# A change to a kernel

A Trainium2 kernel in raw Bass. Each change is traced through the code before it is run; then its result is given, and at the end why.

## The inputs

From the reference program:

~~~python
kernel_name = 'mk_prb_d1_jaxref_r4_a33c2a'
~~~

The reference program's inputs, by name, type and shape:

~~~text
L0_attn_x: float32 [4, 2048, 256]
L0_attn_wq1: float32 [128, 128]
L0_attn_bq1: float32 [128]
L0_attn_wk1: float32 [128, 128]
L0_attn_bk1: float32 [128]
L0_attn_wv1: float32 [128, 128]
L0_attn_bv1: float32 [128]
L0_attn_wo1: float32 [128, 128]
L0_attn_bo1: float32 [128]
L0_attn_wq2: float32 [128, 128]
L0_attn_bq2: float32 [128]
L0_attn_wk2: float32 [128, 128]
L0_attn_bk2: float32 [128]
L0_attn_wv2: float32 [128, 128]
L0_attn_bv2: float32 [128]
L0_attn_wo2: float32 [128, 128]
L0_attn_bo2: float32 [128]
L0_attn_g1: float32 [128]
L0_attn_be1: float32 [128]
L0_attn_g2: float32 [128]
L0_attn_be2: float32 [128]
L0_attn_w_ff1: float32 [1024, 256]
L0_attn_b_ff1: float32 [1024]
L0_attn_w_ff2: float32 [256, 1024]
L0_attn_b_ff2: float32 [256]
L0_attn_g_ff: float32 [256]
L0_attn_be_ff: float32 [256]
L0_ffn_W1: float32 [256, 1024]
L0_ffn_b1: float32 [1024]
L0_ffn_W2: float32 [1024, 256]
L0_ffn_b2: float32 [256]
~~~

## The kernel

This version passes the check below. Parts that the changes do not touch are left out, as marked.

~~~python
import numpy as np
import concourse.bass as bass
from concourse import mybir
from contextlib import ExitStack, contextmanager
B, S, D = 4, 2048, 256
DH = D // 2
HEADS, DK = 8, 16
FF = 1024
EPS = 1e-5
ALPHA, BETA = 0.1, 0.1
P = 128
TILES = S // P
CHUNK = 512
CHUNKS = S // CHUNK
CT = CHUNK // P
GROUPS = 2
GH = HEADS // GROUPS
ROW = P // GH
HB = FF // P
SLOT = 1024
SUM_LIMIT = 1e30
GROW = 64.0
K_PART = [0, 0, 1]
# ... lines 24 to 27 left out
PAIRS = HEADS // 2
# ... lines 29 to 40 left out
SAMPLE = 16
MAX_TILES = SLOT // (HEADS * SAMPLE)
MAX_USES = {"sample": TILES * HEADS * SAMPLE // SLOT, "all": HEADS * TILES * 2}
# ... lines 44 to 50 left out
HALF_TOK = HT * P
HALVES = TILES // HT
X_GROW, Y_GROW, W_GROW = 8.0, 4.0, 64.0
# ... lines 54 to 61 left out
class Semaphores:
    def __init__(self, new):
# ... lines 64 to 66 left out
        self.work_made = new("work_made")
        self.work_read = new("work_read")
# ... lines 69 to 73 left out
        self.k_out = new("k_out")
# ... lines 75 to 95 left out
        self.yt_made = new("yt_made")
        self.yt_saved = new("yt_saved")
        self.ff_read = new("ff_read")
        self.back_in = new("back_in")
        self.o_ready = new("o_ready")
        self.stored = new("stored")
        self.step = new("dve_steps")
class Steps:
    def __init__(self, eng, sem):
        self.eng, self.sem, self.base, self.n = eng, sem, 0, 0
# ... lines 106 to 108 left out
    def settle(self, wait=None):
        (wait or self.eng.wait_ge)(*(() if wait is None else (self.eng,)), self.sem, self.base + self.n)
    @contextmanager
    def over(self, times, per):
        base, n = self.base, self.n
        with self.eng.Fori(0, times) as i:
            self.base = base + i * per
            yield i
# ... lines 117 to 123 stand in the diff
        for a in range(2):
            k = self.take(2)
            if a == 1:
                self.branch[0]["turn"] = self.take(1)
# ... lines 128 to 134 stand in the diff
        self.n += k
        return self.n - k
def build(nc, x, packed, w_ff, w_ffn, out):
# ... lines 138 to 141 left out
    with ctx:
# ... lines 143 to 158 left out
        wo = c("wo").rearrange("p (a g n) -> p a g n", a=2, g=GROUPS)
        ident = c("ident")
# ... lines 161 to 167 left out
        slot = [ctx.enter_context(nc.psum_tensor(f"slot{i}", [P, SLOT], f32)) for i in range(4)]
        def sem(name):
            return ctx.enter_context(nc.semaphore(name))
# ... lines 171 to 175 left out
        def hold(eng, semaphore, value):
            eng.wait_ge(semaphore, value)
            eng.sem_inc(held, 1)
# ... lines 179 to 187 left out
        def fast_programs():
# ... lines 189 to 193 left out
            k_st = sb("k_st", [P, PAIRS, S], f16)
            q_st = sb("q_st", [P, PAIRS, S], f16)
            wf_parts = sb("wf_parts", [P, 2, 4 * SLOT], f16)
            w_parts = sb("w_parts", [P, 2, 4 * SLOT], f16)
            att = sb("att", [P, 2, CHUNK])
# ... lines 199 to 206 left out
            negmax = sb("negmax", [P, HEADS, TILES])
# ... lines 208 to 219 left out
            w1_hi, w1_lo = (w_parts[:, i, 0:2 * FF].rearrange("p (k n) -> p k n", k=2) for i in range(2))
            w2_hi, w2_lo = (w_parts[:, i, 2 * FF:4 * FF].rearrange("p (m n) -> p m n", m=HB) for i in range(2))
# ... lines 222 to 228 stand in the diff
            yt_parts = area[:, 0:SLOT].bitcast(f16).rearrange("p (i n) -> p i n", i=2)
            yt_hi, yt_lo = yt_parts[:, 0], yt_parts[:, 1]
# ... lines 231 to 234 left out
            k_parts = p_half[:, 0:PARTS * S].rearrange("p (i s) -> p i s", i=PARTS)
# ... lines 236 to 242 stand in the diff
            work_made = sem("work_made")
            work_read = sem("work_read")
# ... lines 245 to 249 left out
            k_out = sem("k_out")
# ... lines 251 to 254 left out
            stack_in = [sem(f"stack_in_{g}") for g in range(GROUPS)]
            k_first_in = [sem(f"k_first_in_{g}") for g in range(GROUPS)]
# ... lines 257 to 272 left out
            wf_split = sem("wf_split")
            raw_in = sem("raw_in")
            w_split = sem("w_split")
# ... lines 276 to 284 left out
            yt_made = sem("yt_made")
            yt_rounded = sem("yt_rounded")
            yt_saved = sem("yt_saved")
            ff_read = sem("ff_read")
            back_in = sem("back_in")
            o_ready = sem("o_ready")
# ... lines 291 to 296 left out
            def fill(eng, a, g, stack, parts, which, landed):
                pairs = slice(GH // 2 * g, GH // 2 * (g + 1))
                for half in range(2):
                    for r, part in enumerate(parts):
                        src = part_dram[a, which, part, DK * GH * g:DK * GH * (g + 1), :]\
                            .rearrange("(n h d) s -> h d n s", h=2, d=DK)[half]
                        at = HALF * half + DK * r
                        eng.dma_start(stack[at:at + DK, pairs, :], src).then_inc(landed[g], 16)
                    if which:
                        at = HALF * half + STACK
                        eng.dma_start(stack[at:at + 2, pairs, :], m_dram[a, :, GH * g + half:GH * (g + 1):2, :])\
                            .then_inc(landed[g], 16)
            def sync_program(sp):
# ... lines 310 to 312 left out
                def prologue(b):
                    for a in range(2):
                        br = 2 * b + a
# ... lines 316 to 327 stand in the diff
                    sp.dma_start(second[:, i % 2], src).then_inc(second_in[i % 2], 16)
# ... lines 329 to 358 left out
                sp.sem_inc(stored, 16)
                sp.sem_inc(second_out, 32)
                load_x(0)
                sp.dma_start(con[:, :], packed).then_inc(consts_in, 16)
                sp.dma_start(w_raw, w_ffn).then_inc(raw_in, 16)
                sp.dma_start(wf_raw, w_ff).then_inc(wf_in, 16)
                sp.wait_ge(ones_made, 1)
                for pair in range(PAIRS):
                    for half in range(2):
                        at = HALF * half + STACK
                        sp.dma_start(k_st[at:at + 2, pair, :], k_ones).then_inc(ones_out, 16)
# ... lines 370 to 372 left out
            def pool_program(pool):
                def spilled(br):
                    hold(pool, k_out, 16 * (br + 1) + 16)
                    hold(pool, q_out, 16 * (br + 1) + 16)
# ... lines 377 to 389 stand in the diff
                    for g in range(GROUPS):
                        hold(pool, pv_done, TILES * (UNITS2 * b + CHUNKS * (g + 1)) + 2)
                        fill(pool, 1, g, k_st, K_PART, 0, stack_in)
                        fill(pool, 1, g, q_st, Q_PART, 1, stack_in)
                def first_y(b, cc):
                    n = CHUNKS * b + cc
                    y4 = resid[:, CT * cc:CT * (cc + 1), :]
                    pool.wait_ge(y_normal, n + 1)
                    pool.tensor_tensor(y4, y4, rows("gamma", CT), ALU.mult).then_inc(y_scaled, 1)
                    pool.wait_ge(y_scaled, n + 1)
                    pool.tensor_tensor(y4, y4, rows("beta", CT), ALU.add).then_inc(y_ready, 1)
                def nets(b):
                    for cc in range(CHUNKS):
                        for m in range(HB):
# ... lines 404 to 426 stand in the diff
                pool.memset(k_ones, GROW * GROW).then_inc(ones_made, 1)
# ... lines 428 to 430 left out
                pool.tensor_scalar(b1_grown[:, :], c("b1"), X_GROW * W_GROW, None, ALU.mult).then_inc(bias_grown, 1)
                pool.tensor_scalar(bf_grown[:, :], c("b_ff1"), Y_GROW * W_GROW, None, ALU.mult).then_inc(bias_grown, 1)
# ... lines 433 to 439 stand in the diff
                    for j in range(4):
                        k, tok = j // 2, slice((j % 2) * SLOT, (j % 2 + 1) * SLOT)
                        if k == 0:
                            copy(j, xt[0][:, tok])
                        act.wait_ge(work_made, b * order.uses + j + 1)
                        act.activation(xt_hi[:, k, tok], slot[j][:, :], ACT.Identity, scale=X_GROW).then_inc(act_saved, 1)
                    for a in range(2):
                        br = 2 * b + a
                        at = order.branch[a]
                        for which, (parts, first) in enumerate(((k_parts, at["k"]), (q_parts, at["q"]))):
# ... lines 450 to 452 left out
                            act.wait_ge(q_out if which else k_out, 16 * (br + 1))
                            for i in range(2):
                                act.wait_ge(work_made, b * order.uses + first + i + 1)
                                act.activation(parts[:, 0, i * SLOT:(i + 1) * SLOT], slot[(first + i) % 4][:, :], ACT.Identity,
                                               bias=bqk[:, 2 * a + which:2 * a + which + 1]).then_inc(first_part, 1)
# ... lines 458 to 463 stand in the diff
                                     lambda flat: flat.rearrange("p (t n) -> p t n", t=8)).then_inc(act_saved, 1)
                def first(b):
                    act.wait_ge(raw_in, 16)
# ... lines 467 to 472 stand in the diff
                def attention(b):
                    for n in range(UNITS2 * STEPS):
                        act.wait_ge(scores_made, UNITS2 * STEPS * b + n + 1)
# ... lines 476 to 486 stand in the diff
                        for m in range(HB):
                            bank = slot[m // 2 % 2][:, (m % 2) * CHUNK:(m % 2 + 1) * CHUNK]
                            act.wait_ge(hid_made, HB * n + m + 1)
                            act.wait_ge(hid_ready, HB * n + m + 1)
# ... lines 491 to 507 stand in the diff
                act.sem_inc(q_out, 16)
                act.wait_ge(consts_in, 16)
                batches(act, first, middle, last)
            def vector_program(dve):
# ... lines 512 to 573 left out
                def add_projection(b, n):
# ... lines 575 to 582 left out
                    dve.tensor_tensor(part, side.rearrange("p (t n) -> p t n", t=CT), part, ALU.add).then_inc(out_read, 1)
                def hidden_half(b, i, k):
                    n = HB * (HALVES * b + i) + k
                    bank = side[:, (k % 2) * HALF_TOK:(k % 2 + 1) * HALF_TOK]
                    dve.wait_ge(hid2_made, n + 1)
                    dve.tensor_scalar(hid_one[:, :], bank, b1_grown[:, k:k + 1], 0.0, ALU.add, ALU.max).then_inc(hid2_read, 1)
# ... lines 589 to 591 left out
                    dve.tensor_tensor(hid_lo[:, k, :], hid_one[:, :], hid_hi[:, k, :], ALU.subtract).then_inc(hid2_ready, 1)
# ... lines 593 to 602 left out
                def first_y(b, cc):
                    n = CHUNKS * b + cc
# ... lines 605 to 614 stand in the diff
                    dve.wait_ge(stored, 16 * (n + 1))
                    dve.wait_ge(net_done, n + 2)
# ... lines 617 to 623 stand in the diff
                    step(dve.tensor_tensor(o4, o4, rows("gamma_ff", CT), ALU.mult))
                    step.settle()
                    dve.wait_ge(back_in, 16 * (n + 1))
                    dve.tensor_tensor(o4, o4, x4, ALU.add).then_inc(o_ready, 1)
                    dve.wait_ge(o_ready, n + 2)
                def prologue(b, before=None):
                    w0 = b * order.uses
                    def made(j):
                        dve.wait_ge(work_made, w0 + j + 1)
                    def pass_on(use):
                        dve.wait_ge(act_saved, ACT_USES * b + use + 1)
                        dve.sem_inc(work_read, 1)
                    def low_part(j):
                        k, tok = j // 2, slice((j % 2) * SLOT, (j % 2 + 1) * SLOT)
                        dve.wait_ge(act_saved, ACT_USES * b + j + 1)
                        dve.scalar_tensor_tensor(xt_lo[:, k, tok], slot[j][:, :], X_GROW, xt_hi[:, k, tok], ALU.mult, ALU.subtract)\
                            .then_inc(work_read, 1)
                    def turn(a):
                        place = order.branch[a]["turn"]
                        made(place)
                        src = slot[place % 4][:, 0:P]
                        if a == 1 or not isinstance(b, int):
                            dve.wait_ge(m_out, 16 * (2 * b + a))
                        step(dve.tensor_scalar(negmax_t[:, 0, :], src, GROW ** -2, None, ALU.mult))
                        step.settle()
                        dve.scalar_tensor_tensor(negmax_t[:, 1, :], src, GROW ** -2, negmax_t[:, 0, :], ALU.mult, ALU.subtract)\
                            .then_inc(negmax_parts, 1)
                        dve.wait_ge(negmax_parts, 2 * b + a + 1)
                        dve.sem_inc(work_read, 1)
# ... lines 653 to 664 left out
                    for a in range(2):
                        br = 2 * b + a
# ... lines 667 to 670 left out
                        def split(which, parts, first, halves=range(2)):
                            for i in halves:
                                lo, hi = i * SLOT, (i + 1) * SLOT
                                dve.wait_ge(first_part, 4 * br + 2 * which + i + 1)
                                dve.scalar_tensor_tensor(parts[:, 1, lo:hi], slot[(first + i) % 4][:, :], bqk[:, 2 * a + which:2 * a + which + 1],
                                                         parts[:, 0, lo:hi], ALU.add, ALU.subtract).then_inc(parts_ready, 1)
                                dve.wait_ge(parts_ready, 4 * br + 2 * which + i + 1)
                                dve.sem_inc(work_read, 1)
# ... lines 679 to 684 left out
                        dve.tensor_tensor(k_diag[:, :, :], k_parts[:, 0:1, 0:S:S // SAMPLE].broadcast_to([P, HEADS, SAMPLE]),
                                          c("own").rearrange("p (h n) -> p h n", n=1).broadcast_to([P, HEADS, SAMPLE]),
                                          ALU.mult).then_inc(diag_ready, 1)
# ... lines 688 to 693 stand in the diff
                                pass_on(ACT_HOLT + i)
                        split(1, q_parts, at["q"])
                        for i in range(2):
                            pass_on(ACT_VALUES[a] + i)
# ... lines 698 to 703 stand in the diff
                                              slot[(at["max"] + i) % 4][:, :].rearrange("p (t h k) -> p t h k", h=HEADS, k=SAMPLE),
                                              AX.X, ALU.max, negate=True).then_inc(work_read, 1)
# ... lines 706 to 718 left out
                def attention(b, next_norm):
                    for n in range(UNITS2):
# ... lines 721 to 742 left out
                        else:
# ... lines 744 to 757 left out
                            if not next_norm and n in NORM_UNITS:
                                i_ = NORM_UNITS.index(n)
                                lo = i_ % 2 * 2 * FF
                                weights_fine(((4 + i_, (w_parts, wf_parts)[i_ // 2][:, 0, lo:lo + 2 * FF],
                                               (W1_LIMIT, W2_LIMIT, WF1_LIMIT, W2_LIMIT)[i_]),))
                            if n in Y_UNITS:
# ... lines 764 to 775 stand in the diff
                    prologue(b + 1, b)
                    nets(b)
                def last(b):
# ... lines 779 to 781 left out
                    invert(0)
# ... lines 783 to 794 stand in the diff
                dve.wait_ge(consts_in, 16)
                dve.tensor_scalar(c("wqk"), c("wqk"), GROW, None, ALU.mult).then_inc(grown, 1)
                dve.tensor_scalar(c("bqk"), c("bqk"), GROW, None, ALU.mult).then_inc(grown, 1)
                dve.wait_ge(grown, 2)
# ... lines 799 to 807 stand in the diff
                last(B - 1)
# ... lines 809 to 812 left out
                dve.tensor_reduce(least[:, :], slot[0][0:1, 0:P], AX.X, ALU.min).then_inc(added, 1)
# ... lines 814 to 819 stand in the diff
                    pe.wait_ge(att_ready, u + 1)
                    if n == UNITS2 - 1:
                        pe.wait_ge(net2_read, HT * HALVES * (b + 1))
                    elif n % 2:
                        pe.wait_ge(hid2_read, HB * (HALVES * b + i) + 4)
# ... lines 825 to 831 stand in the diff
                    if k == 4 and i > 0:
                        pe.wait_ge(out_read, UNITS2 * b + 2 * i)
                    elif k > 0:
                        pe.wait_ge(hid2_read, HB * h + k)
                    elif i > 0:
                        pe.wait_ge(net2_read, HT * h)
                    bank = side[:, (k % 2) * HALF_TOK:(k % 2 + 1) * HALF_TOK]
# ... lines 839 to 845 stand in the diff
                    t, first = k // 4, 2 * (k % 4)
                    if k == 0:
                        pe.wait_ge(hid2_read, HB * (h + 1))
                    if k == 4:
                        pe.wait_ge(out_read, UNITS2 * b + 2 * i + 1)
                    for m in (first, first + 1):
# ... lines 852 to 861 stand in the diff
                        pe.wait_ge(work_read, w0 + j + 1)
                    def transpose8(j, src):
# ... lines 864 to 874 stand in the diff
                        if j == 3 and before is not None:
                            out_projection(before, UNITS2 - 1)
                            pe.wait_ge(out_read, UNITS2 * b)
                        transpose8(j, lambda t: xn[:, 8 * (j % 2) + t, (j // 2) * DH:(j // 2 + 1) * DH])
                    for a in range(2):
                        br = 2 * b + a
                        at = order.branch[a]
                        def project(which, first):
                            for i in range(2):
# ... lines 884 to 887 left out
                                mm.then_inc(work_made, 1)
# ... lines 889 to 895 stand in the diff
                                bank = slot[j % 4][:, (k % 2) * CHUNK:(k % 2 + 1) * CHUNK]
                                if k == 0:
                                    free(at["state"])
# ... lines 899 to 901 left out
                                if k == 1:
                                    pe.sem_inc(work_made, 1)
# ... lines 904 to 913 left out
                                if k % 2:
                                    mm.then_inc(work_made, 1)
                        project(1, at["q"])
                        for i in range(2):
                            free(at["v"] + i)
                            for t in range(8):
                                tok = 8 * i + t
                                mm = pe.matmul(slot[(at["v"] + i) % 4][:, t * P:(t + 1) * P], xt[a][:, tok * P:(tok + 1) * P], wv[:, a, :],
                                               start=True, stop=True)
                            mm.then_inc(work_made, 1)
                        if a == 0:
# ... lines 925 to 930 stand in the diff
                            free(at["max"] + i)
                            for t in range(MAX_TILES):
                                tok = slice((MAX_TILES * i + t) * P, (MAX_TILES * i + t + 1) * P)
                                cols = slice(t * HEADS * SAMPLE, (t + 1) * HEADS * SAMPLE)
# ... lines 935 to 943 stand in the diff
                        if kt == 0 and c_ == 0:
                            hold(pe, stack_in[g], 16 * ((K_LOADS + 2 * Q_LOADS) * b + (Q_LOADS, K_LOADS + 2 * Q_LOADS)[a]))
                            if a == 0:
                                hold(pe, k_first_in[g], 16 * K_LOADS * (b + 1))
# ... lines 948 to 953 stand in the diff
                                               q_st[rows_, pair, c_ * CHUNK:(c_ + 1) * CHUNK], start=True, stop=True)
                            mm.then_inc(scores_made, 1)
                    scores(0, 0)
                    for unit, (a, g, c_) in enumerate(UNIT_LIST):
                        u = UNITS2 * b + unit
                        net_kts = FIRST_NET_KTS if unit == 0 else NET_KTS
                        for kt in range(TILES):
# ... lines 961 to 964 left out
                            if kt in net_kts:
                                (second_out_part if unit % 2 else second_hidden)(b, unit // 2, net_kts.index(kt))
                            if kt == PROJECTION_KT and unit > 0:
# ... lines 968 to 973 stand in the diff
                                mm = pe.matmul(o_bank[ROW * j:ROW * j + DK + 1, :], v_sb[:, a, kt, GH * g + j, :],
# ... lines 975 to 999 stand in the diff
                                    mm = pe.matmul(slot[m // 2 % 2][:, (m % 2) * CHUNK:(m % 2 + 1) * CHUNK], w[:, k, m * P:(m + 1) * P],
                                                   src[:, k * CHUNK:(k + 1) * CHUNK], start=(r + k == 0), stop=(r == 2 and k == 1))
# ... lines 1002 to 1008 stand in the diff
                                for r, (src, w) in enumerate(((h_hi, wf2_hi), (h_hi, wf2_lo), (h_lo, wf2_hi))):
                                    mm = pe.matmul(bank[:, t * D:(t + 1) * D], src[:, m, t * P:(t + 1) * P], w[:, m, :],
                                                   start=(m == 0 and r == 0), stop=(m == HB - 1 and r == 2))
                        mm.then_inc(net_done, 1)
# ... lines 1013 to 1028 stand in the diff
                pe.wait_ge(consts_in, 16)
                batches(pe, first, middle, last)
                pe.wait_ge(added, 2)
                pe.transpose(slot[0][0:1, 0:P], all_fine[:, :], ident).then_inc(checked, 1)
            return sync_program, pool_program, scalar_program, vector_program, tensor_program
        def general_programs():
# ... lines 1035 to 1043 left out
            att = xt
# ... lines 1045 to 1048 left out
            k_st = nc.alloc_sbuf_tensor_at("k_st_all", [P, PAIRS, S], f32r, offset=stacks_at)
            q_st = nc.alloc_sbuf_tensor_at("q_st_all", [P, PAIRS, S], f32r, offset=stacks_at + PAIRS * S * 4)
            scratch = over("scratch_all", [P, SLOT])
            negmax = over("negmax_all", [P, HEADS, TILES])
# ... lines 1053 to 1062 left out
            def raw(ap):
# ... lines 1064 to 1066 left out
            nets = stacks[:, 0].rearrange("p h s -> p (h s)")
# ... lines 1068 to 1084 left out
            order = Order(MAX_USES["all"])
# ... lines 1086 to 1095 left out
            def sync_program(sp):
# ... lines 1097 to 1101 left out
                def prologue(b):
                    for a in range(2):
                        br = 2 * b + a
                        for which, (parts, out) in enumerate(((k_parts, s.k_out), (q_parts, s.q_out))):
                            hold(sp, s.parts_ready, 4 * br + 2 * which + 2)
                            sp.dma_start(part_dram[a, which].rearrange("i p s -> p i s"), raw(parts)).then_inc(out, 16)
                        hold(sp, s.negmax_parts, br + 1)
                        sp.dma_start(m_dram[a].rearrange("i h (t n) -> (h t) i n", t=TILES), raw(negmax_t)).then_inc(s.m_out, 16)
# ... lines 1110 to 1142 left out
            def pool_program(pool):
# ... lines 1144 to 1150 left out
                def fill(a, g, stack, parts, which):
                    pairs = slice(GH // 2 * g, GH // 2 * (g + 1))
                    for half in range(2):
                        for r, part in enumerate(parts):
                            src = part_dram[a, which, part, DK * GH * g:DK * GH * (g + 1), :]\
                                .rearrange("(n h d) s -> h d n s", h=2, d=DK)[half]
                            at = HALF * half + DK * r
                            pool.dma_start(raw(stack[at:at + DK, pairs, :]), src).then_inc(s.stack_in[g], 16)
                        at = HALF * half + STACK
                        src = m_dram[a, :, GH * g + half:GH * (g + 1):2, :] if which else ones_dram[:, 0:GH // 2, :]
                        pool.dma_start(raw(stack[at:at + 2, pairs, :]), src).then_inc(s.stack_in[g], 16)
# ... lines 1162 to 1170 left out
                def prologue(b):
                    first_q(b)
                    fill_k(0, 0)
                    for cc in range(CHUNKS):
                        second_net(b, cc)
                    fill_k(0, 1)
                    fill_q(0, 1)
                    residual(b)
# ... lines 1179 to 1313 left out
                    def turn(a):
                        place = order.branch[a]["turn"]
                        made(place)
                        src = slot[place % 4][:, 0:P]
                        if a == 1 or not isinstance(b, int):
                            dve.wait_ge(s.m_out, 16 * (2 * b + a))
                        step(dve.tensor_scalar(negmax_t[:, 0, :], src, GROW ** -2, None, ALU.mult))
                        step.settle()
                        dve.scalar_tensor_tensor(negmax_t[:, 1, :], src, GROW ** -2, raw(negmax_t[:, 0, :]), ALU.mult, ALU.subtract)\
                            .then_inc(s.negmax_parts, 1)
                        dve.wait_ge(s.negmax_parts, 2 * b + a + 1)
                        dve.sem_inc(s.work_read, 1)
# ... lines 1326 to 1414 left out
                def first_y(b, cc, y4=y4):
                    n = CHUNKS * b + cc
                    srcs = [resid[:, ds(cc * CT + t, 1), a * DH:(a + 1) * DH].rearrange("p t n -> p (t n)")
                            for t in range(CT) for a in range(2)]
                    normalise(srcs, [y4[:, t, a * DH:(a + 1) * DH] for t in range(CT) for a in range(2)])
                    step(dve.tensor_tensor(y4, y4, rows("gamma", CT), ALU.mult))
                    step.settle()
                    dve.tensor_tensor(y4, y4, rows("beta", CT), ALU.add).then_inc(s.y_ready, 1)
                    dve.wait_ge(s.y_ready, n + 2)
# ... lines 1424 to 1481 left out
                    def free(j):
                        pe.wait_ge(s.work_read, w0 + j + 1)
# ... lines 1484 to 1487 left out
                    def turn(a):
                        at = order.branch[a]
                        pe.wait_ge(s.work_read, w0 + at["max"] + MAX_USES["all"] + 4)
                        free(at["turn"])
                        pe.transpose(slot[at["turn"] % 4][:, 0:P], negmax[:, :, :].rearrange("p h t -> p (h t)"), ident).then_inc(s.work_made, 1)
# ... lines 1493 to 1589 left out
                def transpose_y(n, y, bank, read):
                    pe.wait_ge(s.y_ready, n + 2)
                    pe.wait_ge(s.ff_read, read)
                    for k in range(2):
                        for t in range(CT):
                            mm = pe.transpose(bank[:, k * CHUNK + t * P:k * CHUNK + (t + 1) * P], y[:, t, k * P:(k + 1) * P], ident)
                    mm.then_inc(s.yt_made, 1)
# ... lines 1597 to 1732 left out
    wo = np.zeros((GH, ROW, 2, GROUPS, DH), np.float32)
# ... lines 1734 to 1766 left out
~~~

## The check

Each version is built for the chip and then run in the instruction-level simulator with its race detector on. The run must end, and the outputs must be finite and agree with the reference within bounds. A version can fail by a data race, a semaphore race, a deadlock, NaN or inf, wrong values, a read of memory that it has not written, or a refusal by the build. The simulator fills memory that was never written with NaN and refuses most reads of bytes that still belong to an earlier tile.

## Change 1, to the kernel above

~~~diff
--- before.py
+++ after.py
@@ -117,7 +117,7 @@
             assert self.n == n + per, (self.n - n, per)
         self.base, self.n = base, n + times * per
 class Order:
-    def __init__(self, max_uses):
+    def __init__(self, max_uses, y=False):
         self.n = 0
         self.turn = self.take(4)
         self.branch = []
@@ -128,7 +128,7 @@
             state = self.take(1) if a == 0 else None
             holt = self.take(2) if a == 0 else None
             self.branch.append(dict(k=k, state=state, holt=holt, q=self.take(2), v=self.take(2),
-                                    back=self.take(2) if a == 0 else None,
+                                    back=self.take(2) if a == 0 else None, y=self.take(1) if a and y else None,
                                     max=self.take(max_uses), turn=self.take(1) if a else None))
         self.uses = self.n
     def take(self, k):
@@ -222,7 +222,7 @@
             wf1_hi, wf1_lo = (wf_parts[:, i, 0:2 * FF].rearrange("p (k n) -> p k n", k=2) for i in range(2))
             wf2_hi, wf2_lo = (wf_parts[:, i, 2 * FF:4 * FF].rearrange("p (m n) -> p m n", m=HB) for i in range(2))
             wf_raw = resid[:, :, :].rearrange("p t n -> p (t n)")
-            w_raw = q_st[:, :, :].rearrange("p h s -> p (h s)").bitcast(f32)
+            w_raw = wf_parts[:, :, :].rearrange("p i n -> p (i n)").bitcast(f32)
             hid_flat = hid_parts[:, :, :, :].rearrange("p i m n -> p (i m n)")
             k_ones = hid_flat[0:2, 0:S]
             xt = area[:, 0:S], area[:, S:2 * S]
@@ -236,7 +236,7 @@
             q_parts = p_half[:, PARTS * S:2 * PARTS * S].rearrange("p (i s) -> p i s", i=PARTS)
             h_hi, h_lo = (p_half[:, i * HB * CHUNK:(i + 1) * HB * CHUNK].rearrange("p (m n) -> p m n", m=HB) for i in range(2))
             o_bank, side = slot[3][:, 0:CHUNK], slot[3][:, CHUNK:]
-            order = Order(MAX_USES["sample"])
+            order = Order(MAX_USES["sample"], True)
             x_in = [sem(f"x_in_{cc}") for cc in range(CHUNKS)]
             xn_ready = sem("xn_ready")
             xn_used = sem("xn_used")
@@ -316,12 +316,12 @@
                         for which, (parts, out_sem) in enumerate(((k_parts, k_out), (q_parts, q_out))):
                             hold(sp, parts_ready, 4 * br + 2 * which + 2)
                             sp.dma_start(part_dram[a, which].rearrange("i p s -> p i s"), parts).then_inc(out_sem, 16)
+                        if a == 1:
+                            hold(sp, k_out, 16 * br + 16)
+                            for g in range(GROUPS):
+                                fill(sp, 0, g, k_st, K_PART, 0, k_first_in)
                         hold(sp, negmax_parts, br + 1)
                         sp.dma_start(m_dram[a].rearrange("i h (t n) -> (h t) i n", t=TILES), negmax_t[:, :, :]).then_inc(m_out, 16)
-                        if a == 0:
-                            hold(sp, k_out, 16 * (br + 1) + 16)
-                            for g in range(GROUPS):
-                                fill(sp, 0, g, k_st, K_PART, 0, k_first_in)
                 def load_half(b, i):
                     hold(sp, second_out, 16 * (HALVES * b + max(i, 1) + 1))
                     src = x_v[ds(b, 1), :, HT * i:HT * (i + 1), :].rearrange("b p t d -> p (b t) d")
@@ -377,13 +377,11 @@
                     hold(pool, m_out, 16 * (br + 1))
                 def prologue(b):
                     spilled(2 * b)
-                    if isinstance(b, int):
-                        pool.wait_ge(w_split, 2)
                     for g in range(GROUPS):
                         fill(pool, 0, g, q_st, Q_PART, 1, stack_in)
                 def residual(b):
                     hold(pool, work_read, b * order.uses + order.branch[0]["back"] + 2 + 4)
-                    pool.wait_ge(ff_read, CHUNKS * b + 1)
+                    pool.wait_ge(ff_read, CHUNKS * b + 2)
                     pool.tensor_tensor(resid[:, :, :], xn[:, :, :], rows("bo", TILES), ALU.add).then_inc(xn_used, 1)
                 def refill(b):
                     spilled(2 * b + 1)
@@ -404,23 +402,23 @@
                             n = HB * (CHUNKS * b + cc) + m
                             pool.wait_ge(hid_read, n + 1 + 4)
                             pool.tensor_tensor(h_lo[:, m, :], h_one[:, m % 2, :], h_hi[:, m, :], ALU.subtract).then_inc(hid_ready, 1)
-                        if cc + 2 < CHUNKS:
-                            first_y(b, cc + 2)
+                        if cc == 0:
+                            first_y(b, CHUNKS - 1)
                 def first(b):
                     prologue(b)
                     pool.wait_ge(wf_split, 2)
                     residual(b)
                 def middle(b):
                     refill(b)
-                    first_y(b, 0)
-                    first_y(b, 1)
+                    for cc in range(CHUNKS - 1):
+                        first_y(b, cc)
                     prologue(b + 1)
                     nets(b)
                     residual(b + 1)
                 def last(b):
                     refill(b)
-                    first_y(b, 0)
-                    first_y(b, 1)
+                    for cc in range(CHUNKS - 1):
+                        first_y(b, cc)
                     nets(b)
                 pool.sem_inc(y_ready, 1)
                 pool.sem_inc(hid_ready, 2)
@@ -433,7 +431,7 @@
                 pool.wait_ge(ones_out, 16 * HEADS)
                 batches(pool, first, middle, last)
             def scalar_program(act):
-                def prologue(b):
+                def prologue(b, before=None):
                     def copy(use, dst, form=lambda flat: flat):
                         act.wait_ge(work_made, b * order.uses + use + 1)
                         return act.activation(dst, form(slot[use % 4][:, :]), ACT.Identity)
@@ -458,6 +456,9 @@
                         for i in range(2):
                             copy(at["v"] + i, v_sb[:, a, 8 * i:8 * (i + 1), :, 0:DK],
                                  lambda flat: flat.rearrange("p (t h n) -> p t h n", t=8, n=DK)).then_inc(act_saved, 1)
+                        if a == 1 and before is not None:
+                            act.wait_ge(work_made, b * order.uses + at["y"] + 1)
+                            act.activation(yt_hi, slot[at["y"] % 4][:, :], ACT.Identity, scale=Y_GROW).then_inc(yt_rounded, 1)
                         if a == 0:
                             for i in range(2):
                                 copy(at["back"] + i, xn[:, 8 * i:8 * (i + 1), DH:D],
@@ -467,6 +468,7 @@
                     act.activation(w_parts[:, 0], w_raw, ACT.Identity, scale=W_GROW).then_inc(w_split, 1)
                     prologue(b)
                     act.wait_ge(wf_in, 16)
+                    act.wait_ge(w_split, 2)
                     act.activation(wf_parts[:, 0], wf_raw, ACT.Identity, scale=W_GROW).then_inc(wf_split, 1)
                     hold(act, k_out, 16 * 2 * (b + 1) + 16)
                     hold(act, q_out, 16 * 2 * (b + 1) + 16)
@@ -476,11 +478,10 @@
                         if n % 2 == 0:
                             act.wait_ge(pv_done, UNITS2 * TILES * b + n // 2 + 1)
                         act.activation(p_sb[:, n % 4, :], slot[n % 3][:, :], ACT.Exp, scale=0.25 / GROW ** 2).then_inc(exp_done, 1)
-                def round_y(b, cc):
-                    act.wait_ge(yt_made, CHUNKS * b + cc + 1)
+                def round_y(b, cc, ahead):
+                    act.wait_ge(yt_made, (CHUNKS - 1) * b + cc + ahead)
                     act.activation(yt_hi, slot[2 + cc % 2][:, :], ACT.Identity, scale=Y_GROW).then_inc(yt_rounded, 1)
-                def nets(b):
-                    round_y(b, 0)
+                def nets(b, ahead=0):
                     for cc in range(CHUNKS):
                         n = CHUNKS * b + cc
                         act.wait_ge(net_done, n + 1)
@@ -491,17 +492,19 @@
                             act.activation(h_one[:, m % 2, :], bank, ACT.Relu, bias=bf_grown[:, m:m + 1])
                             act.activation(h_hi[:, m, :], bank, ACT.Relu, bias=bf_grown[:, m:m + 1]).then_inc(hid_read, 1)
                         if cc + 1 < CHUNKS:
-                            round_y(b, cc + 1)
+                            round_y(b, cc + 1, ahead)
                 def middle(b):
                     attention(b)
                     act.wait_ge(stored, 16 * (CHUNKS * b + 1))
-                    prologue(b + 1)
+                    prologue(b + 1, b)
                     hold(act, k_out, 16 * 2 * (b + 2) + 16)
                     hold(act, q_out, 16 * 2 * (b + 2) + 16)
                     nets(b)
                 def last(b):
                     attention(b)
-                    nets(b)
+                    act.wait_ge(yt_made, (CHUNKS - 1) * b + 1)
+                    act.activation(yt_hi, slot[2][:, :], ACT.Identity, scale=Y_GROW).then_inc(yt_rounded, 1)
+                    nets(b, 1)
                 act.sem_inc(exp_done, 3)
                 act.sem_inc(hid_read, 4)
                 act.sem_inc(k_out, 16)
@@ -605,10 +608,10 @@
                     dve.wait_ge(out_read, UNITS2 * b + UNITS2 - CHUNKS + cc + 1)
                     normalise([resid[:, CT * cc + t, a * DH:(a + 1) * DH] for t in range(CT) for a in range(2)])
                     dve.sem_inc(y_normal, 1)
-                def low_y(b, cc):
+                def low_y(b, cc, bank):
                     n = CHUNKS * b + cc
                     dve.wait_ge(yt_rounded, n + 1)
-                    dve.scalar_tensor_tensor(yt_lo, slot[2 + cc % 2][:, :], Y_GROW, yt_hi, ALU.mult, ALU.subtract).then_inc(yt_saved, 1)
+                    dve.scalar_tensor_tensor(yt_lo, bank[:, :], Y_GROW, yt_hi, ALU.mult, ALU.subtract).then_inc(yt_saved, 1)
                 def finish(b, cc):
                     n = CHUNKS * b + cc
                     y4 = resid[:, CT * cc:CT * (cc + 1), :]
@@ -617,7 +620,7 @@
                     dve.wait_ge(y_ready, n + 2)
                     dve.scalar_tensor_tensor(o4, slot[2 + cc % 2][:, :].rearrange("p (t n) -> p t n", t=CT), 1.0 / (Y_GROW * W_GROW * W_GROW), y4,
                                              ALU.mult, ALU.add).then_inc(ff_read, 1)
-                    dve.wait_ge(ff_read, n + 2)
+                    dve.wait_ge(ff_read, n + 3)
                     step(dve.tensor_tensor(o4, o4, rows("b_ff2", CT), ALU.add))
                     step.settle()
                     normalise([o4[:, t, :] for t in range(CT)])
@@ -688,6 +691,11 @@
                         if at["holt"] is not None:
                             for k in range(2, CHUNKS):
                                 save_state(k)
+                            if before is not None:
+                                first_y(before, 2)
+                            else:
+                                dve.wait_ge(w_split, 1)
+                                dve.scalar_tensor_tensor(w_parts[:, 1], w_raw, W_GROW, w_parts[:, 0], ALU.mult, ALU.subtract).then_inc(w_split, 1)
                             dve.wait_ge(state_saved, CHUNKS * (b + 1))
                             dve.sem_inc(work_read, 1)
                             for i in range(2):
@@ -698,6 +706,11 @@
                         if a == 0:
                             for i in range(2):
                                 pass_on(ACT_BACK + i)
+                        else:
+                            if before is not None:
+                                low_y(before, 0, slot[at["y"] % 4])
+                                dve.wait_ge(yt_saved, CHUNKS * before + 1)
+                            dve.sem_inc(work_read, 1)
                         for i in range(MAX_USES["sample"]):
                             made(at["max"] + i)
                             dve.tensor_reduce(negmax[:, :, MAX_TILES * i:MAX_TILES * (i + 1)].rearrange("p h t -> p t h"),
@@ -764,12 +777,10 @@
                                 first_y(b, Y_UNITS.index(n))
                             second_tile(b, i, 1)
                 def nets(b):
-                    low_y(b, 0)
+                    first_y(b, CHUNKS - 1)
                     for cc in range(CHUNKS):
-                        if cc + 2 < CHUNKS:
-                            first_y(b, cc + 2)
                         if cc + 1 < CHUNKS:
-                            low_y(b, cc + 1)
+                            low_y(b, cc + 1, slot[2 + (cc + 1) % 2])
                         finish(b, cc)
                 def middle(b):
                     attention(b, True)
@@ -783,12 +794,14 @@
                     invert(1)
                     attended(b, UNITS2 - 1)
                     add_projection(b, UNITS2 - 1)
+                    low_y(b, 0, slot[2])
+                    first_y(b, 2)
                     nets(b)
                     check_sums(b, UNITS2 - 1)
                 dve.sem_inc(work_read, 4)
                 dve.sem_inc(o_read, 1)
-                for semaphore in (ff_read, o_ready):
-                    dve.sem_inc(semaphore, 1)
+                dve.sem_inc(ff_read, 2)
+                dve.sem_inc(o_ready, 1)
                 for q in range(CHUNKS):
                     layer_norm(0, q)
                 first_state(0)
@@ -799,9 +812,8 @@
                 dve.tensor_tensor(c("b2"), c("b2"), c("beta_ff"), ALU.add).then_inc(added, 1)
                 dve.wait_ge(added, 1)
                 prologue(0)
-                for raw, parts, done in ((w_raw, w_parts, w_split), (wf_raw, wf_parts, wf_split)):
-                    dve.wait_ge(done, 1)
-                    dve.scalar_tensor_tensor(parts[:, 1], raw, W_GROW, parts[:, 0], ALU.mult, ALU.subtract).then_inc(done, 1)
+                dve.wait_ge(wf_split, 1)
+                dve.scalar_tensor_tensor(wf_parts[:, 1], wf_raw, W_GROW, wf_parts[:, 0], ALU.mult, ALU.subtract).then_inc(wf_split, 1)
                 dve.wait_ge(bias_grown, 2)
                 with step.over(B - 1, PER_MIDDLE) as b:
                     middle(b)
@@ -814,6 +826,11 @@
                 dve.wait_ge(added, 3)
                 dve.tensor_scalar(again[:, :], least[:, :], 0.5, None, ALU.is_lt).then_inc(flagged, 1)
             def tensor_program(pe):
+                def narrow(out, lhs, rhs, start, stop):
+                    for r in range(P // ROW):
+                        mm = pe.matmul(out[ROW * r:ROW * (r + 1), :], lhs[:, ROW * r:ROW * (r + 1)], rhs, start=start, stop=stop,
+                                       skip_group_check=True)
+                    return mm
                 def out_projection(b, n):
                     a, g, c_ = UNIT_LIST[n]
                     u, i = UNITS2 * b + n, (n + 1) // 2
@@ -825,7 +842,7 @@
                     else:
                         pe.wait_ge(net2_read, HT * (HALVES * b + i) + 1)
                     for t in range(CT):
-                        mm = pe.matmul(side[:, t * P:(t + 1) * P], att[:, n % 2, t * P:(t + 1) * P], wo[:, a, g, :], start=True, stop=True)
+                        mm = narrow(side[:, t * P:(t + 1) * P], att[:, n % 2, t * P:(t + 1) * P], wo[:, a, g, :], True, True)
                     mm.then_inc(out_made, 1)
                 def second_hidden(b, i, k):
                     h = HALVES * b + i
@@ -839,7 +856,7 @@
                     tok = slice(HALF_TOK * i, HALF_TOK * (i + 1))
                     for n, (w, src) in enumerate(((w1_hi, xt_hi), (w1_hi, xt_lo), (w1_lo, xt_hi))):
                         for f in range(2):
-                            mm = pe.matmul(bank, w[:, f, k * P:(k + 1) * P], src[:, f, tok], start=(n + f == 0), stop=(n == 2 and f == 1))
+                            mm = narrow(bank, w[:, f, k * P:(k + 1) * P], src[:, f, tok], n + f == 0, n == 2 and f == 1)
                     mm.then_inc(hid2_made, 1)
                 def second_out_part(b, i, k):
                     h = HALVES * b + i
@@ -852,10 +869,15 @@
                         if t == 0:
                             pe.wait_ge(hid2_ready, HB * h + m + 1)
                         for n, (src, w) in enumerate(((hid_hi, w2_hi), (hid_hi, w2_lo), (hid_lo, w2_hi))):
-                            mm = pe.matmul(side[:, t * D:(t + 1) * D], src[:, m, t * P:(t + 1) * P], w[:, m, :],
-                                           start=(m == 0 and n == 0), stop=(m == HB - 1 and n == 2))
+                            mm = narrow(side[:, t * D:(t + 1) * D], src[:, m, t * P:(t + 1) * P], w[:, m, :],
+                                        m == 0 and n == 0, m == HB - 1 and n == 2)
                     if first == HB - 2:
                         mm.then_inc(net2_made, 1)
+                def turn(b, a):
+                    at, w0 = order.branch[a], b * order.uses
+                    pe.wait_ge(work_read, w0 + at["max"] + MAX_USES["sample"] + 4)
+                    pe.wait_ge(work_read, w0 + at["turn"] + 1)
+                    pe.transpose(slot[at["turn"] % 4][:, 0:P], negmax[:, :, :].rearrange("p h t -> p (h t)"), ident).then_inc(work_made, 1)
                 def prologue(b, before=None):
                     w0 = b * order.uses
                     def free(j):
@@ -864,11 +886,6 @@
                         for t in range(8):
                             mm = pe.transpose(slot[j % 4][:, t * P:(t + 1) * P], src(t), ident)
                         mm.then_inc(work_made, 1)
-                    def turn(a):
-                        at = order.branch[a]
-                        pe.wait_ge(work_read, w0 + at["max"] + MAX_USES["sample"] + 4)
-                        free(at["turn"])
-                        pe.transpose(slot[at["turn"] % 4][:, 0:P], negmax[:, :, :].rearrange("p h t -> p (h t)"), ident).then_inc(work_made, 1)
                     pe.wait_ge(work_read, w0 + 4)
                     for j in range(4):
                         pe.wait_ge(normed, CHUNKS * b + 2 * (j % 2) + 2)
@@ -889,7 +906,7 @@
                         pe.wait_ge(work_read, w0 + (2 if a == 0 else order.branch[0]["holt"] + 2) + 4)
                         project(0, at["k"])
                         if a == 1:
-                            turn(0)
+                            turn(b, 0)
                         if at["holt"] is not None:
                             for k in range(CHUNKS):
                                 j = at["holt"] + k // 2
@@ -925,6 +942,11 @@
                             for i in range(2):
                                 free(at["back"] + i)
                                 transpose8(at["back"] + i, lambda t: xt[1][:, (8 * i + t) * P:(8 * i + t + 1) * P])
+                        elif before is not None:
+                            free(at["y"])
+                            transpose_y(before, 0, slot[at["y"] % 4]).then_inc(work_made, 1)
+                        else:
+                            pe.sem_inc(work_made, 1)
                         pe.wait_ge(first_part, 4 * (br + 1))
                         pe.wait_ge(diag_ready, br + 1)
                         for i in range(MAX_USES["sample"]):
@@ -935,9 +957,6 @@
                                 mm = pe.matmul(slot[(at["max"] + i) % 4][:, cols], q_parts[:, 0, tok],
                                                k_diag[:, :, :].rearrange("p h k -> p (h k)"), start=True, stop=True)
                             mm.then_inc(work_made, 1)
-                        if a == 1:
-                            turn(1)
-                    pe.wait_ge(work_read, (b + 1) * order.uses + 4)
                 def attention(b):
                     def scores(unit, kt):
                         a, g, c_ = UNIT_LIST[unit]
@@ -948,6 +967,8 @@
                         for n in (2 * kt, 2 * kt + 1):
                             at = STEPS * unit + n
                             pe.wait_ge(exp_done, UNITS2 * STEPS * b + at - 2 + 3)
+                            if at == 2:
+                                pe.wait_ge(ff_read, CHUNKS * b + 1)
                             for k in range(2):
                                 pair, rows_ = GH // 2 * g + n % 2, slice(HALF * k, HALF * k + ROWS)
                                 mm = pe.matmul(slot[at % 3][:, k * CHUNK:(k + 1) * CHUNK], k_st[rows_, pair, kt * P:(kt + 1) * P],
@@ -968,6 +989,8 @@
                                 out_projection(b, unit - 1)
                             if kt == 0:
                                 pe.wait_ge(o_read, u + 1)
+                                if unit == 0:
+                                    pe.wait_ge(ff_read, CHUNKS * b + 2)
                             pe.wait_ge(exp_done, STEPS * u + 2 * kt + 2 + 3)
                             for j in range(GH):
                                 n = 2 * kt + j // 2
@@ -975,25 +998,27 @@
                                                p_sb[:, n % 4, (j % 2) * CHUNK:(j % 2 + 1) * CHUNK],
                                                start=(kt == 0), stop=(kt == TILES - 1), skip_group_check=True)
                             mm.then_inc(pv_done, 1)
-                def transpose_y(b, cc):
+                def transpose_y(b, cc, bank):
                     n = CHUNKS * b + cc
-                    bank = slot[2 + cc % 2]
                     pe.wait_ge(y_ready, n + 2)
                     if cc >= 2:
-                        pe.wait_ge(ff_read, n)
-                    pe.wait_ge(wf_split, 2)
+                        pe.wait_ge(ff_read, n + 1)
                     for k in range(2):
                         for t in range(CT):
                             mm = pe.transpose(bank[:, k * CHUNK + t * P:k * CHUNK + (t + 1) * P],
                                               resid[:, CT * cc + t, k * P:(k + 1) * P], ident)
-                    mm.then_inc(yt_made, 1)
-                def nets(b):
-                    transpose_y(b, 0)
+                    return mm
+                def nets(b, following=None):
+                    at = order.branch[1]
                     for cc in range(CHUNKS):
                         n = CHUNKS * b + cc
                         bank = slot[2 + cc % 2]
                         pe.wait_ge(yt_saved, n + 1)
                         for m in range(HB):
+                            if following is not None and cc == 0 and m == 2:
+                                pe.wait_ge(work_read, following * order.uses + at["max"] + 1 + 4)
+                            if following is not None and cc == 0 and m == 4:
+                                turn(following, 1)
                             pe.wait_ge(hid_read, HB * n + m + 1)
                             for r, (w, src) in enumerate(((wf1_hi, yt_hi), (wf1_hi, yt_lo), (wf1_lo, yt_hi))):
                                 for k in range(2):
@@ -1002,7 +1027,9 @@
                             mm.then_inc(hid_made, 1)
                         for t in range(CT):
                             if t == CT - 1 and cc + 1 < CHUNKS:
-                                transpose_y(b, cc + 1)
+                                if following is not None and cc == 0:
+                                    pe.wait_ge(work_read, (following + 1) * order.uses + 4)
+                                transpose_y(b, cc + 1, slot[2 + (cc + 1) % 2]).then_inc(yt_made, 1)
                             for m in range(HB):
                                 if t == 0:
                                     pe.wait_ge(hid_ready, HB * n + m + 1 + 2)
@@ -1013,16 +1040,19 @@
                 def first(b):
                     pe.wait_ge(v_ones_made, 2)
                     prologue(b)
+                    turn(b, 1)
+                    pe.wait_ge(work_read, (b + 1) * order.uses + 4)
                     pe.wait_ge(w_split, 2)
                 def middle(b):
                     attention(b)
+                    pe.wait_ge(wf_split, 2)
                     prologue(b + 1, b)
-                    nets(b)
-                    pe.wait_ge(ff_read, CHUNKS * (b + 1) + 1)
+                    nets(b, b + 1)
                 def last(b):
                     attention(b)
                     out_projection(b, UNITS2 - 1)
                     pe.wait_ge(out_read, UNITS2 * (b + 1))
+                    transpose_y(b, 0, slot[2]).then_inc(yt_made, 1)
                     nets(b)
                 pe.sem_inc(pv_done, 2)
                 pe.sem_inc(net_done, 1)
~~~

### Trace

1. Hunks in order.
- `Order` gains `y`, one use on branch 1. The fast order passes True, so the counts of `work_made` and `work_read` move.
- `w_raw` moves from `q_st` to `wf_parts`.
- Sync: the `k_st` fill (`k_first_in`) moves to a == 1.
- Pool: the `w_split` wait is removed, `ff_read` thresholds rise by one, and `first_y` is reordered.
- Scalar: `yt_hi` for cc 0 is made inside the prologue, a `w_split` wait is added, and `yt_made` is recounted.
- Vector: `low_y` takes a bank, the `w_parts[:, 1]` split and `first_y(2)` move into the prologue, and `ff_read` starts at 2.
- Tensor: `narrow` is added, `turn(1)` moves into `nets`, the y transpose moves into the prologue, new `ff_read` waits go into `attention`, and a bare `pe.sem_inc(work_made, 1)` covers the first batch.

2. Order by hand. MAX_USES is 16·8·16/1024 = 2. Turn takes 0–3. Branch 0: k 4,5; state 6; holt 7,8; q 9,10; v 11,12; back 13,14; max 15,16. Branch 1: k 17,18; turn(0) 19; q 20,21; v 22,23; y 24; max 25,26; turn(1) 27. `uses` = 28. Thus y is in slot 0, max in slots 1 and 2, and turn(1) in slot 3. The general order leaves `y` None and takes no use for it.

3. `w_raw`: `wf_parts` holds 2·4096 f16, which is 4096 fp32. That equals 2·256·1024/128, so the size fits. Could the wf split overwrite it early? Scalar now has `act.wait_ge(w_split, 2)` before writing `wf_parts[:, 0]`. The second increment comes from the vector read of `w_raw`, which waits on `w_split` 1, and that follows `raw_in`. The vector write of `wf_parts[:, 1]` waits on `wf_split` 1. The `w_split` wait dropped on Pool guarded `q_st`, which no longer holds `w_raw`.

4. Sync fill. With br = 2b+1, `16 * br + 16` is the old threshold for br = 2b. Could the branch 1 k spill fill that count? `k_parts` is rewritten only after `act.wait_ge(... k_out, 16 * (br + 1))`, which equals 16·(2b+2), the same number. The branch 0 spill has therefore landed before the branch 1 spill is issued.

5. `nets(b, b+1)`. At m = 0,1 slot 0 is written after `yt_saved` n+1, when both y readers are done. At m = 2 the wait is w0+25+1+4, so use 25 in slot 1 has been read. At m = 4 `turn` waits for w0+25+2+4, so use 26 in slot 2 has been read before the net output goes there. Slot 3 takes cc 1's transpose only after (following+1)·28+4, past turn(1). Does the vector engine hang in turn(1)? It waits for use 27, and PE reaches it with the initial `hid_read` 4 and the `yt_saved` made earlier in the same vector prologue. There is no cycle.

6. `ff_read` starts at 2. Slot 2 at `at == 2` waits for 4b+1, which is finish(2) of the previous batch. `o_bank` waits for 4b+2, all four. The removed end wait also covered slots 0 and 1. There PE's own waits on `hid_ready` n·8+m+1+2 follow Pool's wait on `hid_read`, so scalar has read them. Whether unit 0 writes `side` before the kt 0 wait rests on `FIRST_NET_KTS`, which is not printed.

7. y counts. Scalar middle, cc = 1: `yt_made` 3b+1, and only cc 1–3 increment it. Last, b = 3: 10 for cc 0, then 9+1+1 = 11 for cc 1. `yt_hi` lies over `xt[0]`. The branch 0 projections precede the y transpose on PE, MATMULs complete in order, and scalar waits for that transpose. Pool's `first_y` order 0,1,2,3 matches vector's `y_normal` order. The vector step total per middle trip is unchanged, since `first_y(2)` only moves within it.

8. `narrow`: ROW = 32, so outputs start at 0, 32, 64 and 96. A start clears only the written quadrants of the bank, as the Trainium skill's PSUM page states, so the four pieces do not clear each other.

9. First batch, y use: `else: pe.sem_inc(work_made, 1)`. Directly ahead on the same engine, v's i = 1 ends with `mm.then_inc(work_made, 1)` (use 23, count 24), eight matmuls after `free(at["v"] + 1)`. No wait lies between. Is the bare increment ordered after that matmul's completion? The Trainium skill's PSUM page says that semaphore ops are sequencer instructions and wait only for dispatch, so such an increment can fire with the matmul in flight.

10. Who waits there? Scalar `copy(at["v"] + 1, ...)` waits `work_made >= 24`. With v's first half at 23, either the matmul's increment or the bare one can give 24. Scalar would then read slot 3 while PE is still writing it. Elsewhere the code guards this: `dve.wait_ge(parts_ready, ...)` and `dve.wait_ge(yt_saved, ...)` each stand before `dve.sem_inc(work_read, 1)`. The older `pe.sem_inc(work_made, 1)` at k == 1 has left-out lines before it, so whether a wait protects it cannot be told.

11. Does a later line close it? `pe.wait_ge(first_part, ...)` and `free(at["max"])` come after the increment. `free(at["v"] + 1)` precedes the matmuls. Nothing printed closes it. For middle batches the y transpose carries its own increment, so only batch 0 is exposed.

12. Vector's counterpart in batch 0, `dve.sem_inc(work_read, 1)`, follows `pass_on`, whose increment comes after a wait on `act_saved`. The preceding reads are settled, so that one is sound.

13. Weighing: slots, thresholds and aliases close. The open point is the unguarded `pe.sem_inc(work_made, 1)` in the first prologue, which lets two increments meet scalar's wait for 24. The forecast is a semaphore race in batch 0. The doubt is whether the simulator retires PE's bare increment behind its matmuls.

Verdict before the run: it fails with a semaphore race (chance of passing: 46 in 100).

### Result

The version failed with a semaphore race.

~~~text
SemaphoreRace: PE (I-19183) increments semaphore 111:work_made from 24 to 25 and is not ordered after Activation (I-1432)'s wait for it >= 21, which can be met by PE (I-19161) (incremented it to 21) and also by this update: on hardware the wait may pass after either.
~~~

## Trying a fix

Step 9 found it: PE I-19183 is the bare increment from 24 to 25. Step 10 looked at scalar's wait for 24; the message names its earlier wait for 21, use 20, which I-19161 ends. The increment must follow all four waits, 21 to 24.

~~~diff
--- before.py
+++ after.py
@@ -947,4 +947,5 @@
                             transpose_y(before, 0, slot[at["y"] % 4]).then_inc(work_made, 1)
                         else:
+                            pe.wait_ge(work_read, w0 + at["y"] + 4)
                             pe.sem_inc(work_made, 1)
                         pe.wait_ge(first_part, 4 * (br + 1))
~~~

`work_read` 28 is use 23's `pass_on`: four initial counts plus uses 0 to 23. It follows scalar's saves, so the waits for 21 to 24 come before the increment. Vector reaches 28 without needing use 24, so no cycle appears. The remaining doubt is the unprinted lines and the later batches, where `ff_read`, the y transpose and the moved turn have not yet been shown free of a second fault. Chance of passing: 77 in 100.

The patched version passed the check.

The run confirms that `pe.wait_ge(work_read, w0 + at["y"] + 4)` cures the race; the patched version was not run on a chip. "must follow all four waits" is too strong: following the matmul increments those waits count would also do. In batch 0 it orders more than the race needs: the first max product otherwise needs use 21 read, now 23. The `pe.sem_inc(work_made, 1)` at k == 1 rests on left-out lines.

## Why change 1 failed

The Trainium skill's PSUM page decides it: an increment on a sequencer instruction waits only for dispatch, one on a matmul fires at completion. Before the change, batch 0 had no y use to count, so q's and v's counts came from their own matmuls, in program order. By the same page a chip could be harmed: scalar could read slot 0 while PE writes it, giving stale sums or a bank collision.

The trace in hindsight. Step 9 decided it, by asking whether the bare increment is ordered behind matmuls in flight.

Steps 10 and 13 name only the wait for 24. That one is exposed, but so are 21, 22 and 23. The `free(at["v"] + 1)` quoted in step 11 proves reads only through use 19.

Steps 2 and 7 hold when recounted: 28 uses, with y at 24, and `yt_made` 10 and 11.

The result settles step 13's doubt: the checker does not order the bare increment behind the matmuls. Step 6 (`FIRST_NET_KTS`) and step 10's remark on k == 1 rest on left-out lines.

To carry over. When an engine's bare `sem_inc` raises a semaphore that its own engine instructions also increment, find how far the last wait before it proves that those increments have landed or that the waits for them have passed. With no drain between and every increment 1, as here, a wait for any later count, up to the last of those increments, can be met by the bare one while the instructions are in flight.
